# A change to a kernel

A Trainium2 kernel in raw Bass. Each change is traced through the code before it is run; then its result is given, and at the end why.

## The inputs

From the reference program:

~~~python
kernel_name = 'mk_cond_seq_d2_seqx_r8_2f1e09'
~~~

The reference program's inputs, by name, type and shape:

~~~text
x: float32 [16, 128, 128]
cond_1024: float32 [16, 128]
mask_BxS_bf0: bool [16, 128]
mask_BxSxSx11_ik0: int32 [16, 128, 128, 11]
L0_cond_w_adaln1: float32 [256, 128]
L0_cond_b_adaln1: float32 [256]
L0_cond_w_adaln2: float32 [256, 128]
L0_cond_b_adaln2: float32 [256]
L0_cond_wq: float32 [128, 128]
L0_cond_bq: float32 [128]
L0_cond_wk: float32 [128, 128]
L0_cond_bk: float32 [128]
L0_cond_wv: float32 [128, 128]
L0_cond_bv: float32 [128]
L0_cond_wo: float32 [128, 128]
L0_cond_bo: float32 [128]
L0_cond_w1: float32 [512, 128]
L0_cond_b1: float32 [512]
L0_cond_w2: float32 [128, 512]
L0_cond_b2: float32 [128]
L1_cond_W_self: float32 [128, 256]
L1_cond_b_self: float32 [128]
L1_cond_w_bias: float32 [11]
L1_cond_b_bias: float32 []
L1_cond_Wq: float32 [2, 128, 128]
L1_cond_bq: float32 [2, 128]
L1_cond_Wk: float32 [2, 128, 128]
L1_cond_bk: float32 [2, 128]
L1_cond_Wout: float32 [2, 16, 8, 128]
L1_cond_bout: float32 [2, 128]
~~~

## The kernel

This version passes the check below. Parts that the changes do not touch are left out, as marked.

~~~python
from contextlib import ExitStack
import numpy as np
import concourse.bass as bass
from concourse import mybir
ALU = mybir.AluOpType
ACT = mybir.ActivationFunctionType
AX = mybir.AxisListType
F32 = mybir.dt.float32
BF16 = mybir.dt.bfloat16
I32 = mybir.dt.int32
U8 = mybir.dt.uint8
P = 128
B = 16
NH = 16
HD = 8
MC = 4
GB = 4
NG = B // GB
GT = GB * P
M = 20
L = 11
HC = 6
CHUNK_HEAD = (0, 6, 10)
CHUNK_NEW = (0, 0, 2)
ROWS = HC * M
QK_SCALE = float(1.0 / np.sqrt(HD))
EPS = 1e-5
NEG = -9000000000000000.0
MASKED = -1e30
Q_PARTS = (0, 0, 1, 1, 0, 2)
K_PARTS = (0, 1, 0, 1, 2, 0)
ROW_MASK = len(Q_PARTS) * HD
ROW_NEGMAX = ROW_MASK + 1
ROWS_S = ROW_NEGMAX
ROWS_ST = ROW_NEGMAX + 3
N_STACK = 2 * len(Q_PARTS) + 2
W_NAMES = (("wq", P), ("wk", P), ("wv", P), ("wa1", 2 * P), ("cond", B), ("wa2", 2 * P), ("ws", 2 * P),
           ("wo", P), ("w1", MC * P), ("w2", MC * P), ("gq", 2 * P), ("gk", 2 * P), ("gout", 6 * HC * HD))
W_AT = {}
# ... lines 40 to 43 left out
W_COLS = _n
W_FIRST = W_AT["wo"]
V_NAMES = (("bq", 1), ("bk", 1), ("bv", 1), ("bo", 0), ("ba1", 2), ("ba2", 2), ("bself", 1), ("b1", MC),
           ("b2", 1), ("gbq", 2), ("gbk", 2), ("gbout", 2))
V_AT = {}
# ... lines 49 to 52 left out
V_COLS = _n
def build(nc, x, wall, vecs, bo_row, edge_w, mask_cols, mask_row, adj, out):
    with ExitStack() as ctx:
        def sb(name, shape, dt=F32):
            return ctx.enter_context(nc.sbuf_tensor(name, shape, dt))
        def sem(name):
            return ctx.enter_context(nc.semaphore(name))
        psum = ctx.enter_context(nc.psum_tensor("psum", [P, 8, 512], F32))
# ... lines 61 to 66 left out
        mask_neg = sb("mask_neg", [1, B * P], BF16)
        keep = sb("keep", [P, B])
        ident = sb("ident", [P, P])
        ident_bf = sb("ident_bf", [P, P], BF16)
        ones_bf = sb("ones_bf", [4, B * P], BF16)
        ones_col = sb("ones_col", [P, B])
        head_mask = sb("head_mask", [P, NH])
        chunk_mask = sb("chunk_mask", [ROWS, HC * HD])
        batch_mask = sb("batch_mask", [B, B * P])
        minus_half = sb("minus_half", [P, GB])
        bq_scaled = sb("bq_scaled", [P, 1])
        gbq_scaled = sb("gbq_scaled", [P, 2])
        bself_bout = sb("bself_bout", [P, 1])
        ada = sb("ada", [P, 4, B])
        q_vec = sb("q_vec", [B, P])
        x_all = sb("x_all", [P, B, P])
        v_mem = sb("v_mem", [P, B * NH * (HD + 1)])
        v_aug = v_mem[:].rearrange("p (b h d) -> p b h d", b=B, h=NH)
        parts_mem = sb("parts_mem", [P, 3 * 2 * B * P], BF16)
        parts = parts_mem[:].rearrange("p (a s t) -> p a s t", a=3, s=2)
        attn_all = sb("attn_all", [P, B, P])
        x1T_all = parts_mem[:].bitcast(F32)[:, 0:B * P]
        feat_all = parts_mem[:].bitcast(F32)[:, B * P:3 * B * P].rearrange("p (a t) -> p a t", a=2)
        sfT_all = v_mem[:, 0:B * P]
        stats = sb("stats", [P, GB, 6])
        mean_var = sb("mean_var", [P, GB, 2])
# ... lines 93 to 95 left out
        norm_mem = sb("norm_mem", [P, 2 * GT])
        split_mem = sb("split_mem", [P, 4 * GT])
        xn = norm_mem[:, 0:GT].rearrange("p (b d) -> p b d", b=GB)
        nT = norm_mem[:, GT:2 * GT]
        qk32 = split_mem[:, 0:2 * GT].rearrange("p (s t) -> p s t", s=2)
        rest = split_mem[:, 2 * GT:4 * GT].rearrange("p (s t) -> p s t", s=2)
        stack_mem = sb("stack_mem", [P, 2 * GB * NH * P], BF16)
        q_stack, k_stack = (stack_mem[0:64, n * GB * NH * P:(n + 1) * GB * NH * P].rearrange(
            "p (b h t) -> p b h t", b=GB, h=NH) for n in range(2))
        row_max = sb("row_max", [P, NH])
        neg_all = sb("neg_all", [P, P], BF16)
        neg_parts = neg_all[:, 0:3 * NH].rearrange("p (a h) -> p a h", a=3)
        neg_rest = sb("neg_rest", [P, NH])
        neg_rows = sb("neg_rows", [3 * NH, 2, P], BF16)
        probs_mem = sb("probs_mem", [P, 4 * 512])
        probsT = probs_mem[:].rearrange("p (c t) -> p c t", c=4)
        v_fixed = sb("v_fixed", [P, GB, NH, HD + 1])
        o_rows = sb("o_rows", [P, 2, 512])
        den_inv = sb("den_inv", [P, NH])
        attn_g, x_bo, x1, xn2 = (split_mem[:, n * GT:(n + 1) * GT].rearrange("p (b d) -> p b d", b=GB)
                                 for n in range(4))
        attnT = norm_mem[:, 0:GT]
        n2T = norm_mem[:, GT:2 * GT]
        hT = probs_mem[:].rearrange("p (c t) -> p c t", c=MC)
        nonzero = sb("nonzero", [B, GT])
        adj_int = sb("adj_int", [P, B * M * L], I32)
        adj_f = sb("adj_f", [P, B * M * L])
        edge_bias = sb("edge_bias", [P, 2, B * M])
        edge_sum = sb("edge_sum", [P, 2, B * M])
        edge_keep = sb("edge_keep", [P, 2, B * M])
        feat = sb("feat", [P, GB, 2, P])
        key_feat = sb("key_feat", [P, GB, HC, M])
        gqT = sb("gqT", [P, GB, 2, P])
        gkT = sb("gkT", [P, GB, 2, M])
        HM = NH * M
        graph_mem = stack_mem[:].bitcast(F32)
        k_blocks = graph_mem[:, 0:8 * HM].rearrange("p (b d n) -> p b d n", b=GB, d=2)
        gw = graph_mem[:, 8 * HM:12 * HM].rearrange("p (b d n) -> p b d n", b=2, d=2)
        aff = graph_mem[:, 12 * HM:16 * HM].rearrange("p (b d n) -> p b d n", b=2, d=2)
        aff_b = graph_mem[:, 16 * HM:20 * HM].rearrange("p (b d n) -> p b d n", b=2, d=2)
        aff_max = sb("aff_max", [P, 2, 2, NH])
        aff_c = sb("aff_c", [P, 2, 2, NH * M])
        gwT = sb("gwT", [ROWS, 6 * P])
        v_blocks = sb("v_blocks", [ROWS, GB, 6, HC, HD + 1])
        gden_inv = sb("gden_inv", [P, 2 * NH])
        gout_d = sb("gout_d", [P, 2, 2, P])
        gout_sum = sb("gout_sum", [P, 2, P])
        g_pre = sb("g_pre", [P, P])
        y_all = attn_all
        names = """x_loaded w_loaded wrest_loaded small_loaded ones_made ident_made ident_bf_made masks_made
            head_mask_a chunk_mask_a chunk_mask_b batch_mask_a batch_mask_b keep_made mask_neg_made bias_made condT_in ada_ready ada_done qvec_ready bank6_read
            stack_ones_in
            ln1_stats ln1_mv ln1_eps ln1_rstd xn_ready xT_ready nT_ready q_ready k_ready v_ready qk_copied v_done
            keep_col split_hi split_r split_mid split_done
            s_ready max_done neg_zeroed neg_hi neg_r neg_mid neg_done neg_turned neg_copied st_ready exp_done pv_done
# ... lines 151 to 156 left out
            gw_turned gwT_done feat_copied key_feat_copied vb_ready vblk_done gpv_ready fT_ready gden_done
            gnorm_done gsum_done gpre_done y_done""".split()
        s = {n: sem(n) for n in names}
        stack_in = [sem(f"stack_in{j}") for j in range(GB)]
        negmax_in = [sem(f"negmax_in{j}") for j in range(GB)]
        out_done = [sem(f"out_done{j}") for j in range(GB)]
        def W(name, n=P, at=0):
            return w[:, W_AT[name] + at:W_AT[name] + at + n]
        def V(name, n=1, at=0):
            return vec[:, V_AT[name] + at:V_AT[name] + at + n]
        def bank(k):
            return psum[:, k, :]
        def group(t, g):
            return t[:, bass.ts(g, GT)]
        def known(b):
            return isinstance(b, int)
        def reuse(eng, semaphore, value, b, first):
            if not known(b) or b >= first:
                eng.wait_ge(semaphore, value)
        block = ctx.enter_context(nc.Block())
        @block.sync
        def _(sp):
            sp.dma_start(x_all[:, 0:GB, :], x[0:GB].rearrange("b t d -> t b d")).then_inc(s["x_loaded"], 16)
            sp.dma_start(w[:, 0:W_FIRST], wall[:, 0:W_FIRST]).then_inc(s["w_loaded"], 16)
            sp.dma_start(x_all[:, GB:, :], x[GB:].rearrange("b t d -> t b d")).then_inc(s["x_loaded"], 16)
            sp.dma_start(w[:, W_FIRST:], wall[:, W_FIRST:]).then_inc(s["wrest_loaded"], 16)
            sp.wait_ge(s["ones_made"], 1)
            for j in range(GB):
                sp.dma_start(q_stack[ROW_MASK:ROW_MASK + 1, j], ones_bf[0:1, :]).then_inc(s["stack_ones_in"], 16)
                sp.dma_start(k_stack[ROW_NEGMAX:ROW_NEGMAX + 3, j], ones_bf[0:3, :]).then_inc(s["stack_ones_in"], 16)
            sp.wait_ge(s["mask_neg_made"], 1)
            sp.wait_ge(s["keep_col"], 1)
            def stack(g, j):
                b = GB * g + j
                sp.wait_ge(s["split_done"], g + 1)
                reuse(sp, s["pv_done"], 4 * (b - GB) + 4, b, GB)
                for side, buf, which in ((0, q_stack, Q_PARTS), (1, k_stack, K_PARTS)):
                    for n, part in enumerate(which):
                        sp.dma_start(buf[n * HD:(n + 1) * HD, j], parts[:, part, side, bass.ts(b, P)]).then_inc(
                            stack_in[j], 16)
                sp.dma_start(k_stack[ROW_MASK:ROW_MASK + 1, j],
                             mask_neg[0:1, bass.ts(b, P)].unsqueeze(1).to_broadcast([1, NH, P])).then_inc(
                                 stack_in[j], 16)
                sp.dma_start(v_fixed[:, j], v_aug[:, bass.ds(b, 1)].rearrange("p b h d -> p (b h) d")).then_inc(
                    stack_in[j], 16)
            def negmax(g, j):
                b = GB * g + j
                sp.wait_ge(s["neg_copied"], b + 1)
                sp.dma_start(q_stack[ROW_NEGMAX:ROW_NEGMAX + 3, j], neg_rows[:, j % 2, :]).then_inc(negmax_in[j], 16)
            stack(0, 0)
            stack(0, 1)
            for j in range(GB):
                if j >= 1:
                    negmax(0, j - 1)
                stack((j + 2) // GB, (j + 2) % GB)
            with sp.Fori(1, NG - 1) as g:
                for j in range(GB):
                    negmax(g - (j == 0), (j - 1) % GB)
                    stack(g + (j + 2) // GB, (j + 2) % GB)
            for j in range(GB):
                negmax(NG - 1 - (j == 0), (j - 1) % GB)
                if j + 2 < GB:
                    stack(NG - 1, j + 2)
            negmax(NG - 1, GB - 1)
            with sp.Fori(0, NG) as g:
                for j in range(GB):
                    b = GB * g + j
                    sp.wait_ge(s["y_done"], b + 1)
                    sp.dma_start(out[bass.ds(b, 1)].rearrange("b t d -> t b d"), y_all[:, bass.ds(b, 1), :]).then_inc(out_done[j], 16)
            for j in range(GB):
                sp.wait_ge(out_done[j], 16 * NG)
        @block.gpsimd
        def _(pool):
            nc.gpsimd.memset(ones_bf[:], 1.0).then_inc(s["ones_made"], 1)
            nc.gpsimd.memset(ident[:], 0.0).then_inc(s["ident_made"], 1)
            pool.wait_ge(s["ident_made"], 1)
            nc.gpsimd.affine_select(out=ident[:], in_=ident[:], compare_op=ALU.not_equal, fill=1.0, base=0,
                                    pattern=[[-1, P]], channel_multiplier=1).then_inc(s["ident_made"], 1)
            nc.gpsimd.memset(minus_half[:], -0.5).then_inc(s["masks_made"], 1)
            pool.wait_ge(s["ident_made"], 2)
            nc.gpsimd.tensor_copy(ident_bf[:], ident[:]).then_inc(s["ident_bf_made"], 1)
            nc.gpsimd.memset(neg_all[:], 0.0).then_inc(s["neg_zeroed"], 1)
            pool.wait_ge(s["masks_made"], 1)
            def rstd_of(eps_sem, rstd_sem, g):
                pool.wait_ge(eps_sem, g + 1)
                nc.gpsimd.tensor_tensor(rstd[:], var_eps[:], minus_half[:], ALU.pow).then_inc(rstd_sem, 1)
            with pool.Fori(0, NG) as g:
                rstd_of(s["ln1_eps"], s["ln1_rstd"], g)
            pool.wait_ge(s["keep_made"], 1)
            nc.gpsimd.tensor_copy(v_aug[:, :, :, HD], keep[:].unsqueeze(2).to_broadcast([P, B, NH])).then_inc(
                s["keep_col"], 1)
            nc.gpsimd.memset(head_mask[:], 1.0).then_inc(s["head_mask_a"], 1)
            nc.gpsimd.memset(chunk_mask[:], 1.0).then_inc(s["chunk_mask_a"], 1)
            nc.gpsimd.memset(batch_mask[:], 1.0).then_inc(s["batch_mask_a"], 1)
            nc.gpsimd.memset(ones_col[:], 1.0).then_inc(s["masks_made"], 1)
            def band(t, sem_a, width, pattern):
                pool.wait_ge(sem_a, 1)
                lo = [[-width * n if n else 0, c] for n, c in pattern]
                nc.gpsimd.affine_select(out=t, in_=t, compare_op=ALU.is_ge, fill=0.0, base=0,
                                        pattern=lo, channel_multiplier=1).then_inc(sem_a, 1)
                pool.wait_ge(sem_a, 2)
                hi = [[width * n if n else 0, c] for n, c in pattern]
                nc.gpsimd.affine_select(out=t, in_=t, compare_op=ALU.is_ge, fill=0.0, base=width - 1,
                                        pattern=hi, channel_multiplier=-1).then_inc(s["masks_made"], 1)
            band(head_mask[:], s["head_mask_a"], HD, [[1, NH]])
            band(chunk_mask[:].rearrange("p (h d) -> p h d", h=HC), s["chunk_mask_a"], M, [[1, HC], [0, HD]])
            band(batch_mask[:].rearrange("p (b t) -> p b t", b=B), s["batch_mask_a"], 1, [[1, B], [0, P]])
            pool.wait_ge(s["masks_made"], 5)
            for j in range(GB):
                nc.gpsimd.tensor_copy(
                    v_blocks[:, j, :, :, HD],
                    chunk_mask[:].rearrange("p (h d) -> p h d", h=HC)[:, :, 0].unsqueeze(1).to_broadcast([ROWS, 6, HC])
                ).then_inc(s["masks_made"], 1)
            for d in range(2):
                if d:
                    pool.wait_ge(s["edge_bias_done"], d)
                pool.dma_start(adj_int[:], adj[d]).then_inc(s["adj_loaded"], 16)
                pool.wait_ge(s["adj_loaded"], 16 * (d + 1))
                if d:
                    pool.wait_ge(s["edge_sum_done"], d)
                nc.gpsimd.tensor_copy(adj_f[:], adj_int[:]).then_inc(s["adj_cast"], 1)
                pool.wait_ge(s["adj_cast"], d + 1)
                nc.gpsimd.tensor_tensor(
                    adj_int[:].bitcast(F32).rearrange("p (e l) -> p e l", l=L), adj_f[:].rearrange("p (e l) -> p e l", l=L),
                    edge_all[:, 0:L].unsqueeze(1).to_broadcast([P, B * M, L]), ALU.mult).then_inc(s["edge_prod"], 1)
            def fixed_copies(g):
                pool.wait_ge(s["norm_done"], GB * g + GB)
                reuse(pool, s["attn_turned"], g, g, 1)
                nc.gpsimd.tensor_copy(attn_g, attn_all[:, bass.ts(g, GB), :]).then_inc(s["attn_g_ready"], 1)
                reuse(pool, s["x1_ready"], g, g, 1)
                nc.gpsimd.tensor_tensor(x_bo, x_all[:, bass.ts(g, GB), :],
# ... lines 288 to 307 left out
            def sum_directions(b, j):
                pool.wait_ge(s["gnorm_done"], b + 1)
                reuse(pool, s["gpre_done"], b - 1, b, 2)
                nc.gpsimd.tensor_tensor(gout_sum[:, j % 2], gout_d[:, j % 2, 0], gout_d[:, j % 2, 1], ALU.add).then_inc(s["gsum_done"], 1)
# ... lines 312 to 328 left out
        def _(act):
            act.dma_start(vec[:], vecs).then_inc(s["small_loaded"], 16)
            act.dma_start(mask_c[:], mask_cols).then_inc(s["small_loaded"], 16)
            act.dma_start(mask_r[:], mask_row).then_inc(s["small_loaded"], 16)
            act.dma_start(bo_all[:], bo_row.to_broadcast([P, P])).then_inc(s["small_loaded"], 16)
            act.dma_start(edge_all[:], edge_w.to_broadcast([P, L + 1])).then_inc(s["small_loaded"], 16)
            act.wait_ge(s["ada_done"], 4)
            act.wait_ge(s["bias_made"], 3)
            def project_in(g):
                act.wait_ge(s["xT_ready"], g + 1)
                for j in range(GB):
                    nc.scalar.activation(nT[:, bass.ts(j, P)], psum[:, 0, bass.ts(j, P)], ACT.Identity,
                                         scale=ada[:, 0, bass.ds(g * GB + j, 1)],
                                         bias=ada[:, 1, bass.ds(g * GB + j, 1)]).then_inc(s["nT_ready"], 1)
                act.wait_ge(s["q_ready"], g + 1)
                reuse(act, s["split_r"], g, g, 1)
                nc.scalar.activation(qk32[:, 0, :], bank(1), ACT.Identity, scale=QK_SCALE, bias=bq_scaled[:]).then_inc(s["qk_copied"], 1)
                act.wait_ge(s["k_ready"], g + 1)
                nc.scalar.activation(qk32[:, 1, :], bank(2), ACT.Identity, bias=V("bk")).then_inc(s["qk_copied"], 1)
            project_in(0)
            with act.Fori(1, NG) as g:
                project_in(g)
            def exp(b, c):
                quad = 4 * b + c
                act.wait_ge(s["st_ready"], quad + 1)
                reuse(act, s["pv_done"], quad - 3, b, 1)
                nc.scalar.activation(probsT[:, c, :], bank(6 + c % 2), ACT.Exp).then_inc(s["exp_done"], 1)
            def copy_negmax(b, j):
                act.wait_ge(s["neg_turned"], b + 1)
                if known(b):
                    if b >= 2:
                        act.wait_ge(negmax_in[(j - 2) % GB], 16 * ((b - 2) // GB + 1))
                nc.scalar.copy(neg_rows[:, j % 2, :], bank(1)[0:3 * NH, 0:P // 2].bitcast(BF16)).then_inc(s["neg_copied"], 1)
            def copy_values(b, j):
                act.wait_ge(s["pv_done"], 4 * b + 4)
                reuse(act, s["o_turned"], b - 1, b, 2)
                nc.scalar.copy(o_rows[:, j % 2, :], bank(3 * (j % 2))).then_inc(s["o_copied"], 1)
            def act_step(g, j):
                b = GB * g + j
# ... lines 368 to 370 left out
                if not known(g) or 3 <= b < B + 3:
                    copy_values(b - 3, (j - 3) % GB)
                if not known(g) or 1 <= b <= B:
                    if not known(g):
                        act.wait_ge(negmax_in[(j - 3) % GB], 16 * (g + (1 if j >= 3 else 0)))
                    copy_negmax(b - 1, (j - 1) % GB)
                if not known(g) or 2 <= b < B + 2:
                    exp(b - 2, 2)
                    exp(b - 2, 3)
# ... lines 380 to 386 left out
            def attn_out(g):
                act.wait_ge(s["attn_turned"], g + 1)
                reuse(act, s["wo_ready"], g, g, 1)
                nc.scalar.activation(attnT, bank(0), ACT.Identity, bias=V("bv")).then_inc(s["attnT_ready"], 1)
# ... lines 391 to 397 left out
            def gelu(g, c):
                act.wait_ge(s["h_ready"], MC * g + c + 1)
                nc.scalar.activation(hT[:, c, :], bank(4 + c % 2), ACT.Gelu, bias=V("b1", 1, c)).then_inc(s["gelu_ready"], 1)
            def self_features(g):
                act.wait_ge(s["sf_ready"], g + 1)
                nc.scalar.activation(group(sfT_all, g), bank(6), ACT.Identity, bias=V("bself")).then_inc(s["sfT_done"], 1)
                nc.scalar.activation(feat_all[:, 1, bass.ts(g, GT)], bank(6), ACT.Identity, bias=bself_bout[:]).then_inc(s["bank6_read"], 1)
# ... lines 405 to 424 left out
            def copies(b, j):
                reuse(act, s["fT_ready"], b - GB + 1, b, GB)
                nc.scalar.copy(feat[:, j], feat_all[:, :, bass.ts(b, P)]).then_inc(s["feat_copied"], 1)
                reuse(act, s["vb_ready"], b - GB + 1, b, GB)
                nc.scalar.copy(key_feat[:, j], sfT_all[:, bass.ds(b * P, M)].unsqueeze(1).to_broadcast([P, HC, M])
                                      ).then_inc(s["key_feat_copied"], 1)
            def graph_exp(b, j):
                act.wait_ge(s["aff_centred"], b + 1)
                reuse(act, s["gw_turned"], b - 1, b, 2)
                nc.scalar.activation(gw[:, j % 2], aff_c[:, j % 2], ACT.Exp).then_inc(s["gw_ready"], 1)
            def graph_weights(b, j):
                act.wait_ge(s["gw_turned"], b + 1)
                reuse(act, s["gpv_ready"], b, b, 1)
                nc.scalar.copy(gwT[:].rearrange("p (d t) -> p d t", d=2),
                               psum[0:ROWS, 3:5, 0:3 * P]).then_inc(s["gwT_done"], 1)
            def graph_act_step(g, j):
                b = GB * g + j
                if not known(g) or 2 <= b < B + 2:
                    graph_exp(b - 2, (j - 2) % GB)
                if not known(g) or b < B:
                    copies(b, j)
                if not known(g) or 2 <= b < B + 2:
                    graph_weights(b - 2, (j - 2) % GB)
                if not known(g) or b + 2 < B:
                    queries_and_keys(b + 2, (j + 2) % GB)
# ... lines 450 to 460 left out
        def _(dve):
# ... lines 462 to 477 left out
            def normalise(dst, src, ready_sem):
                for j in range(GB):
                    nc.vector.tensor_scalar(dst[:, j, :], src(j), mean_var[:, j, 0:1], rstd[:, j:j + 1],
                                            ALU.subtract, ALU.mult).then_inc(ready_sem, 1)
            def batch_of_x(g, j):
                return x_all[:, bass.ds(g * GB + j, 1), :].rearrange("p b d -> p (b d)")
            def ln1(g):
                dve.wait_ge(s["x_loaded"], 32)
                layer_stats(lambda j: batch_of_x(g, j), s["ln1_stats"], s["ln1_mv"], s["ln1_eps"], g)
                dve.wait_ge(s["ln1_rstd"], g + 1)
                reuse(dve, s["xT_ready"], g, g, 1)
                normalise(xn, lambda j: batch_of_x(g, j), s["xn_ready"])
# ... lines 490 to 518 left out
            def quad_max(b, c):
                dve.wait_ge(s["s_ready"], 4 * b + c + 1)
                nc.vector.tensor_reduce(row_max[:, 4 * c:4 * c + 4], bank(4 + c % 2).rearrange("p (h k) -> p h k", h=4),
                                        AX.X, ALU.max).then_inc(s["max_done"], 1)
# ... lines 523 to 542 left out
            def edge_total(d):
                dve.wait_ge(s["adj_cast"], d + 1)
                nc.vector.tensor_reduce(edge_sum[:, d, :], adj_f[:].rearrange("p (e l) -> p e l", l=L),
                                        AX.X, ALU.add).then_inc(s["edge_sum_done"], 1)
            def edge_weighted(d):
                dve.wait_ge(s["edge_prod"], d + 1)
                nc.vector.tensor_reduce(edge_bias[:, d, :], adj_int[:].bitcast(F32).rearrange("p (e l) -> p e l", l=L),
                                        AX.X, ALU.add).then_inc(s["edge_bias_done"], 1)
# ... lines 551 to 612 left out
            def key_blocks(b, j):
                dve.wait_ge(s["gqT_done"], 4 * b + 4)
                reuse(dve, s["aff_ready"], b - GB + 1, b, GB)
                nc.vector.tensor_tensor(
                    k_blocks[:, j].rearrange("p d (h m) -> p d h m", h=NH),
                    gkT[:, j].unsqueeze(2).to_broadcast([P, 2, NH, M]),
                    head_mask[:].unsqueeze(1).unsqueeze(3).to_broadcast([P, 2, NH, M]), ALU.mult).then_inc(s["kblk_done"], 1)
            def mask_aff(b, j):
                dve.wait_ge(s["aff_ready"], b + 1)
# ... lines 622 to 627 left out
            def max_aff(b, j):
                dve.wait_ge(s["aff_biased"], 2 * b + 2)
                reuse(dve, s["aff_centred"], b - 1, b, 2)
                nc.vector.tensor_reduce(aff_max[:, j % 2].rearrange("p d h -> p (d h)"),
                                        aff_b[:, j % 2].rearrange("p d (h m) -> p (d h) m", h=NH), AX.X, ALU.max).then_inc(s["aff_maxed"], 1)
            def value_blocks(b, j):
                dve.wait_ge(s["vb_ready"], b + 1)
                reuse(dve, s["gpv_ready"], b - GB + 1, b, GB)
                nc.vector.tensor_tensor(
                    v_blocks[:, j, :, :, 0:HD], psum[0:ROWS, 2, 0:6 * HC * HD].rearrange("p (k h d) -> p k h d", k=6, h=HC),
                    chunk_mask[:].rearrange("p (h d) -> p h d", h=HC).unsqueeze(1).to_broadcast([ROWS, 6, HC, HD]), ALU.mult
                ).then_inc(s["vblk_done"], 1)
            def graph_normalise(b, j):
                dve.wait_ge(s["gpv_ready"], b + 1)
                o = bank(5)[:, 0:2 * NH * (HD + 1)].rearrange("p (h d) -> p h d", h=2 * NH)
                nc.vector.reciprocal(gden_inv[:], o[:, :, HD]).then_inc(s["gden_done"], 1)
                dve.wait_ge(s["gden_done"], b + 1)
                reuse(dve, s["gsum_done"], b - 1, b, 2)
                nc.vector.tensor_tensor(gout_d[:, j % 2].rearrange("p d (h e) -> p (d h) e", h=NH), o[:, :, 0:HD],
                                        gden_inv[:].unsqueeze(2).to_broadcast([P, 2 * NH, HD]), ALU.mult).then_inc(
                                            s["gnorm_done"], 1)
            def finish(b, j):
                dve.wait_ge(s["gsum_done"], b + 1)
                dve.wait_ge(s["fT_ready"], b + 1)
                nc.vector.tensor_tensor(g_pre[:], bank(1)[:, P:2 * P], gout_sum[:, j % 2], ALU.add).then_inc(s["gpre_done"], 1)
                dve.wait_ge(s["gpre_done"], b + 1)
                nc.vector.scalar_tensor_tensor(y_all[:, bass.ds(b, 1), :].rearrange("p b d -> p (b d)"), g_pre[:], 0.0, bank(1)[:, 0:P], ALU.max, ALU.add).then_inc(
                    s["y_done"], 1)
            def graph_dve_step(g, j):
                b = GB * g + j
                if not known(g) or 1 <= b <= B:
                    mask_aff(b - 1, (j - 1) % GB)
                if not known(g) or 4 <= b < B + 4:
                    graph_normalise(b - 4, j)
                if not known(g) or b + 1 < B:
                    key_blocks(b + 1, (j + 1) % GB)
                if not known(g) or 1 <= b <= B:
                    max_aff(b - 1, (j - 1) % GB)
                if not known(g) or 2 <= b < B + 2:
                    value_blocks(b - 2, (j - 2) % GB)
                if not known(g) or 5 <= b < B + 5:
                    finish(b - 5, (j - 5) % GB)
            dve.wait_ge(s["masks_made"], 5 + GB)
            key_blocks(0, 0)
            for j in range(2 * GB):
                graph_dve_step(j // GB, j % GB)
# ... lines 674 to 679 left out
        def _(pe):
            def mm(dst, lhsT, rhs, start=True, stop=True):
                return nc.tensor.matmul(dst, lhsT, rhs, start=start, stop=stop)
            pe.wait_ge(s["w_loaded"], 16)
            for n in range(4):
                mm(bank(7)[:, n * B:(n + 1) * B], W(("wa1", "wa2")[n // 2], P, n % 2 * P), W("cond", B)).then_inc(s["ada_ready"], 1)
            mm(psum[0:B, 6, 0:P], W("cond", B), W("ws", P, P)).then_inc(s["qvec_ready"], 1)
            pe.wait_ge(s["ident_made"], 2)
            def project_in(g):
                pe.wait_ge(s["xn_ready"], GB * g + GB)
                for j in range(GB):
                    t = nc.tensor.transpose(bank(0)[:, j * P:(j + 1) * P], xn[:, j, :], ident[:])
                t.then_inc(s["xT_ready"], 1)
                pe.wait_ge(s["nT_ready"], GB * g + GB)
                reuse(pe, s["qk_copied"], 2 * g, g, 1)
                mm(bank(1), W("wq"), nT).then_inc(s["q_ready"], 1)
                mm(bank(2), W("wk"), nT).then_inc(s["k_ready"], 1)
                reuse(pe, s["v_done"], GB * g, g, 1)
                for j in range(GB):
                    t = mm(bank(3)[:, j * P:(j + 1) * P], nT[:, j * P:(j + 1) * P], W("wv"))
                t.then_inc(s["v_ready"], 1)
            project_in(0)
            with pe.Fori(1, NG) as g:
                project_in(g)
            def scores(g, j, c):
                quad = 4 * (GB * g + j) + c
                if c == 0:
                    pe.wait_ge(stack_in[j], 16 * N_STACK * (g + 1))
                reuse(pe, s["max_done"], quad - 1, quad, 2)
                for n in range(4):
                    h = 4 * c + n
                    t = mm(bank(4 + c % 2)[:, n * P:(n + 1) * P], q_stack[0:ROWS_S, j, h, :], k_stack[0:ROWS_S, j, h, :])
                t.then_inc(s["s_ready"], 1)
            def turn_negmax(b):
                pe.wait_ge(s["neg_done"], b + 1)
                reuse(pe, s["neg_copied"], b, b, 1)
                nc.tensor.transpose(bank(1)[:, 0:P // 2].bitcast(BF16), neg_all[:], ident_bf[:]).then_inc(s["neg_turned"], 1)
            def scores_T(g, j, c):
                quad = 4 * (GB * g + j) + c
                if c == 0:
                    pe.wait_ge(negmax_in[j], 16 * (g + 1))
                reuse(pe, s["exp_done"], quad - 1, quad, 2)
                for n in range(4):
                    h = 4 * c + n
                    t = mm(bank(6 + c % 2)[:, n * P:(n + 1) * P], k_stack[0:ROWS_ST, j, h, :], q_stack[0:ROWS_ST, j, h, :])
                t.then_inc(s["st_ready"], 1)
            def weighted_values(b, j, c):
                pe.wait_ge(s["exp_done"], 4 * b + c + 1)
                if c == 0:
                    reuse(pe, s["o_copied"], b - 1, b, 2)
                for n in range(4):
                    t = mm(psum[32 * n:32 * n + HD + 1, 3 * (j % 2), c * P:(c + 1) * P], v_fixed[:, j, 4 * c + n, :],
                           probsT[:, c, n * P:(n + 1) * P])
                t.then_inc(s["pv_done"], 1)
            def turn_values(b, j):
                pe.wait_ge(s["o_copied"], b + 1)
                reuse(pe, s["norm_done"], b, b, 1)
                for c in range(4):
                    t = nc.tensor.transpose(bank(2)[:, c * P:(c + 1) * P], o_rows[:, j % 2, c * P:(c + 1) * P], ident[:])
                t.then_inc(s["o_turned"], 1)
            def pe_step(g, j):
                b = GB * g + j
                for c in range(4):
                    if not known(g) or b < B:
                        scores(g, j, c)
                    if c == 1 and (not known(g) or 1 <= b <= B):
                        turn_negmax(b - 1)
                    if not known(g) or 2 <= b < B + 2:
                        scores_T(g - (j < 2), (j - 2) % GB, c)
                    if c == 0:
                        if not known(g) or 3 <= b < B + 3:
                            weighted_values(b - 3, (j - 3) % GB, 3)
                    elif not known(g) or 2 <= b < B + 2:
                        weighted_values(b - 2, (j - 2) % GB, c - 1)
                if not known(g) or 3 <= b < B + 3:
                    turn_values(b - 3, (j - 3) % GB)
            pe.wait_ge(s["stack_ones_in"], 16 * 2 * GB)
            pe.wait_ge(s["ident_bf_made"], 1)
            pe.wait_ge(s["keep_col"], 1)
            pe.wait_ge(s["v_done"], B)
            pe.wait_ge(s["o_zeroed"], 2)
            for j in range(GB):
                pe_step(0, j)
# ... lines 763 to 768 left out
            pe.wait_ge(s["norm_done"], B)
            pe.wait_ge(s["neg_copied"], B)
            pe.wait_ge(s["max_done"], 4 * B)
            pe.wait_ge(s["exp_done"], 4 * B)
            pe.wait_ge(s["masks_made"], 5 + GB)
            def turn_attn(g):
                pe.wait_ge(s["attn_g_ready"], g + 1)
                reuse(pe, s["attnT_ready"], g, g, 1)
                for j in range(GB):
                    t = nc.tensor.transpose(bank(0)[:, j * P:(j + 1) * P], attn_g[:, j, :], ident[:])
                t.then_inc(s["attn_turned"], 1)
            def project(g):
                pe.wait_ge(s["attnT_ready"], g + 1)
                reuse(pe, s["x1_ready"], g, g, 1)
                for j in range(GB):
                    t = mm(bank(1)[:, j * P:(j + 1) * P], attnT[:, j * P:(j + 1) * P], W("wo"))
                t.then_inc(s["wo_ready"], 1)
# ... lines 786 to 856 left out
            def graph_values(b, j):
# ... lines 858 to 860 left out
                for d in range(2):
                    for c in range(3):
                        first = CHUNK_NEW[c]
                        at = (d * NH + CHUNK_HEAD[c] + first) * (HD + 1)
                        n = (HC - first) * (HD + 1)
                        t = mm(bank(5)[:, at:at + n], gwT[:, (d * 3 + c) * P:(d * 3 + c + 1) * P],
                               v_blocks[:, j, 3 * d + c, first:, :].rearrange("p h d -> p (h d)"))
                t.then_inc(s["gpv_ready"], 1)
            def turn_features(b, j):
                pe.wait_ge(s["feat_copied"], b + 1)
                reuse(pe, s["y_done"], b, b, 1)
                for n in range(2):
                    t = nc.tensor.transpose(bank(1)[:, n * P:(n + 1) * P], feat[:, j, n, :], ident[:])
                t.then_inc(s["fT_ready"], 1)
# ... lines 875 to 882 left out
            def value_projection(b, j):
                pe.wait_ge(s["key_feat_copied"], b + 1)
                reuse(pe, s["vblk_done"], b, b, 1)
                mm(psum[0:ROWS, 2, 0:6 * HC * HD], key_feat[:, j].rearrange("p h m -> p (h m)"),
                   W("gout", 6 * HC * HD)).then_inc(s["vb_ready"], 1)
            def graph_pe_step(g, j):
                b = GB * g + j
# ... lines 890 to 910 left out
def kernel(**inputs):
    import concourse.bacc as bacc
    from concourse.bass_utils import run_bass_kernel_spmd
    def a(name):
        return np.asarray(inputs[name])
    def dh(v):
        return v.reshape(NH, HD, *v.shape[1:]).swapaxes(0, 1).reshape(v.shape)
# ... lines 918 to 947 left out
    for name in arrays:
        v = arrays[name] = np.ascontiguousarray(arrays[name])
        args.append(nc.dram_tensor(f"in_{name}", v.shape, mybir.dt.from_np(v.dtype), kind="ExternalInput").ap())
    out = nc.dram_tensor("out_y", (B, P, P), F32, kind="ExternalOutput").ap()
# ... lines 952 to 955 left out
~~~

## The check

Each version is built for the chip and then run in the instruction-level simulator with its race detector on. The run must end, and the outputs must be finite and agree with the reference within bounds. A version can fail by a data race, a semaphore race, a deadlock, NaN or inf, wrong values, a read of memory that it has not written, or a refusal by the build. The simulator fills memory that was never written with NaN and refuses most reads of bytes that still belong to an earlier tile.

## Change 1, to the kernel above

~~~diff
--- before.py
+++ after.py
@@ -33,7 +33,7 @@
 ROW_NEGMAX = ROW_MASK + 1
 ROWS_S = ROW_NEGMAX
 ROWS_ST = ROW_NEGMAX + 3
-N_STACK = 2 * len(Q_PARTS) + 2
+N_STACK = 2 * len(Q_PARTS) + 1
 W_NAMES = (("wq", P), ("wk", P), ("wv", P), ("wa1", 2 * P), ("cond", B), ("wa2", 2 * P), ("ws", 2 * P),
            ("wo", P), ("w1", MC * P), ("w2", MC * P), ("gq", 2 * P), ("gk", 2 * P), ("gout", 6 * HC * HD))
 W_AT = {}
@@ -68,11 +68,11 @@
         keep = sb("keep", [P, B])
         ident = sb("ident", [P, P])
         ident_bf = sb("ident_bf", [P, P], BF16)
-        ones_bf = sb("ones_bf", [4, B * P], BF16)
         ones_col = sb("ones_col", [P, B])
         head_mask = sb("head_mask", [P, NH])
         chunk_mask = sb("chunk_mask", [ROWS, HC * HD])
         batch_mask = sb("batch_mask", [B, B * P])
+        ones_bf = batch_mask[0:3, 0:NH * P // 2].bitcast(BF16)
         minus_half = sb("minus_half", [P, GB])
         bq_scaled = sb("bq_scaled", [P, 1])
         gbq_scaled = sb("gbq_scaled", [P, 2])
@@ -82,11 +82,8 @@
         x_all = sb("x_all", [P, B, P])
         v_mem = sb("v_mem", [P, B * NH * (HD + 1)])
         v_aug = v_mem[:].rearrange("p (b h d) -> p b h d", b=B, h=NH)
-        parts_mem = sb("parts_mem", [P, 3 * 2 * B * P], BF16)
-        parts = parts_mem[:].rearrange("p (a s t) -> p a s t", a=3, s=2)
+        parts = sb("parts", [P, 3, 2, B * P], BF16)
         attn_all = sb("attn_all", [P, B, P])
-        x1T_all = parts_mem[:].bitcast(F32)[:, 0:B * P]
-        feat_all = parts_mem[:].bitcast(F32)[:, B * P:3 * B * P].rearrange("p (a t) -> p a t", a=2)
         sfT_all = v_mem[:, 0:B * P]
         stats = sb("stats", [P, GB, 6])
         mean_var = sb("mean_var", [P, GB, 2])
@@ -99,9 +96,11 @@
         nT = norm_mem[:, GT:2 * GT]
         qk32 = split_mem[:, 0:2 * GT].rearrange("p (s t) -> p s t", s=2)
         rest = split_mem[:, 2 * GT:4 * GT].rearrange("p (s t) -> p s t", s=2)
-        stack_mem = sb("stack_mem", [P, 2 * GB * NH * P], BF16)
-        q_stack, k_stack = (stack_mem[0:64, n * GB * NH * P:(n + 1) * GB * NH * P].rearrange(
-            "p (b h t) -> p b h t", b=GB, h=NH) for n in range(2))
+        SIDE = 2 * NH * GT
+        stack_mem = sb("stack_mem", [P, 2 * SIDE], BF16)
+        q_all, k_all = stack_mem[0:ROWS_ST, 0:SIDE], stack_mem[0:ROWS_ST, SIDE:2 * SIDE]
+        q_stack, k_stack = (t.rearrange("p (g h j t) -> p g h j t", g=2, h=NH, j=GB) for t in (q_all, k_all))
+        late_mem = stack_mem[:].bitcast(F32)
         row_max = sb("row_max", [P, NH])
         neg_all = sb("neg_all", [P, P], BF16)
         neg_parts = neg_all[:, 0:3 * NH].rearrange("p (a h) -> p a h", a=3)
@@ -110,12 +109,14 @@
         probs_mem = sb("probs_mem", [P, 4 * 512])
         probsT = probs_mem[:].rearrange("p (c t) -> p c t", c=4)
         v_fixed = sb("v_fixed", [P, GB, NH, HD + 1])
-        o_rows = sb("o_rows", [P, 2, 512])
+        o_rows = norm_mem[:].rearrange("p (j t) -> p j t", j=2)
         den_inv = sb("den_inv", [P, NH])
         attn_g, x_bo, x1, xn2 = (split_mem[:, n * GT:(n + 1) * GT].rearrange("p (b d) -> p b d", b=GB)
                                  for n in range(4))
         attnT = norm_mem[:, 0:GT]
         n2T = norm_mem[:, GT:2 * GT]
+        x1T_all = late_mem[:, 0:B * P]
+        feat_all = late_mem[:, B * P:3 * B * P].rearrange("p (a t) -> p a t", a=2)
         hT = probs_mem[:].rearrange("p (c t) -> p c t", c=MC)
         nonzero = sb("nonzero", [B, GT])
         adj_int = sb("adj_int", [P, B * M * L], I32)
@@ -123,28 +124,29 @@
         edge_bias = sb("edge_bias", [P, 2, B * M])
         edge_sum = sb("edge_sum", [P, 2, B * M])
         edge_keep = sb("edge_keep", [P, 2, B * M])
-        feat = sb("feat", [P, GB, 2, P])
-        key_feat = sb("key_feat", [P, GB, HC, M])
-        gqT = sb("gqT", [P, GB, 2, P])
-        gkT = sb("gkT", [P, GB, 2, M])
         HM = NH * M
-        graph_mem = stack_mem[:].bitcast(F32)
+        graph_mem = late_mem[:, 3 * B * P:]
         k_blocks = graph_mem[:, 0:8 * HM].rearrange("p (b d n) -> p b d n", b=GB, d=2)
         gw = graph_mem[:, 8 * HM:12 * HM].rearrange("p (b d n) -> p b d n", b=2, d=2)
         aff = graph_mem[:, 12 * HM:16 * HM].rearrange("p (b d n) -> p b d n", b=2, d=2)
         aff_b = graph_mem[:, 16 * HM:20 * HM].rearrange("p (b d n) -> p b d n", b=2, d=2)
+        aff_c = graph_mem[:, 20 * HM:24 * HM].rearrange("p (b d n) -> p b d n", b=2, d=2)
+        feat = graph_mem[:, 24 * HM:24 * HM + GB * 2 * P].rearrange("p (b n t) -> p b n t", b=GB, n=2)
+        at = 24 * HM + GB * 2 * P
+        gqT = graph_mem[:, at:at + GB * 2 * P].rearrange("p (b d t) -> p b d t", b=GB, d=2)
+        gkT = graph_mem[:, at + GB * 2 * P:at + GB * 2 * (P + M)].rearrange("p (b d m) -> p b d m", b=GB, d=2)
+        key_feat = split_mem[:, 0:GB * HC * M].rearrange("p (b h m) -> p b h m", b=GB, h=HC)
         aff_max = sb("aff_max", [P, 2, 2, NH])
-        aff_c = sb("aff_c", [P, 2, 2, NH * M])
-        gwT = sb("gwT", [ROWS, 6 * P])
-        v_blocks = sb("v_blocks", [ROWS, GB, 6, HC, HD + 1])
+        gwT = probs_mem[0:ROWS, 0:6 * P]
+        v_blocks = sb("v_blocks", [ROWS, 2, 6, HC, HD + 1])
         gden_inv = sb("gden_inv", [P, 2 * NH])
-        gout_d = sb("gout_d", [P, 2, 2, P])
-        gout_sum = sb("gout_sum", [P, 2, P])
+        gout_d = probs_mem[:, 6 * P:10 * P].rearrange("p (b d f) -> p b d f", b=2, d=2)
+        gout_sum = split_mem[:, 4 * P:6 * P].rearrange("p (b f) -> p b f", b=2)
         g_pre = sb("g_pre", [P, P])
         y_all = attn_all
         names = """x_loaded w_loaded wrest_loaded small_loaded ones_made ident_made ident_bf_made masks_made
             head_mask_a chunk_mask_a chunk_mask_b batch_mask_a batch_mask_b keep_made mask_neg_made bias_made condT_in ada_ready ada_done qvec_ready bank6_read
-            stack_ones_in
+            stack_in stack_ones_in v_fixed_in
             ln1_stats ln1_mv ln1_eps ln1_rstd xn_ready xT_ready nT_ready q_ready k_ready v_ready qk_copied v_done
             keep_col split_hi split_r split_mid split_done
             s_ready max_done neg_zeroed neg_hi neg_r neg_mid neg_done neg_turned neg_copied st_ready exp_done pv_done
@@ -157,7 +159,6 @@
             gw_turned gwT_done feat_copied key_feat_copied vb_ready vblk_done gpv_ready fT_ready gden_done
             gnorm_done gsum_done gpre_done y_done""".split()
         s = {n: sem(n) for n in names}
-        stack_in = [sem(f"stack_in{j}") for j in range(GB)]
         negmax_in = [sem(f"negmax_in{j}") for j in range(GB)]
         out_done = [sem(f"out_done{j}") for j in range(GB)]
         def W(name, n=P, at=0):
@@ -181,43 +182,24 @@
             sp.dma_start(x_all[:, GB:, :], x[GB:].rearrange("b t d -> t b d")).then_inc(s["x_loaded"], 16)
             sp.dma_start(w[:, W_FIRST:], wall[:, W_FIRST:]).then_inc(s["wrest_loaded"], 16)
             sp.wait_ge(s["ones_made"], 1)
-            for j in range(GB):
-                sp.dma_start(q_stack[ROW_MASK:ROW_MASK + 1, j], ones_bf[0:1, :]).then_inc(s["stack_ones_in"], 16)
-                sp.dma_start(k_stack[ROW_NEGMAX:ROW_NEGMAX + 3, j], ones_bf[0:3, :]).then_inc(s["stack_ones_in"], 16)
+            for t, row, n in ((q_all, ROW_MASK, 1), (k_all, ROW_NEGMAX, 3)):
+                sp.dma_start(t[row:row + n].rearrange("r (a t) -> r a t", t=NH * P),
+                             ones_bf[0:n].unsqueeze(1).to_broadcast([n, SIDE // (NH * P), NH * P])).then_inc(
+                                 s["stack_ones_in"], 16)
             sp.wait_ge(s["mask_neg_made"], 1)
-            sp.wait_ge(s["keep_col"], 1)
-            def stack(g, j):
-                b = GB * g + j
+            def stack(g):
                 sp.wait_ge(s["split_done"], g + 1)
-                reuse(sp, s["pv_done"], 4 * (b - GB) + 4, b, GB)
-                for side, buf, which in ((0, q_stack, Q_PARTS), (1, k_stack, K_PARTS)):
+                reuse(sp, s["st_ready"], 4 * GB * (g - 1), g, 2)
+                for buf, side, which in ((q_stack, 0, Q_PARTS), (k_stack, 1, K_PARTS)):
                     for n, part in enumerate(which):
-                        sp.dma_start(buf[n * HD:(n + 1) * HD, j], parts[:, part, side, bass.ts(b, P)]).then_inc(
-                            stack_in[j], 16)
-                sp.dma_start(k_stack[ROW_MASK:ROW_MASK + 1, j],
-                             mask_neg[0:1, bass.ts(b, P)].unsqueeze(1).to_broadcast([1, NH, P])).then_inc(
-                                 stack_in[j], 16)
-                sp.dma_start(v_fixed[:, j], v_aug[:, bass.ds(b, 1)].rearrange("p b h d -> p (b h) d")).then_inc(
-                    stack_in[j], 16)
-            def negmax(g, j):
-                b = GB * g + j
-                sp.wait_ge(s["neg_copied"], b + 1)
-                sp.dma_start(q_stack[ROW_NEGMAX:ROW_NEGMAX + 3, j], neg_rows[:, j % 2, :]).then_inc(negmax_in[j], 16)
-            stack(0, 0)
-            stack(0, 1)
-            for j in range(GB):
-                if j >= 1:
-                    negmax(0, j - 1)
-                stack((j + 2) // GB, (j + 2) % GB)
-            with sp.Fori(1, NG - 1) as g:
-                for j in range(GB):
-                    negmax(g - (j == 0), (j - 1) % GB)
-                    stack(g + (j + 2) // GB, (j + 2) % GB)
-            for j in range(GB):
-                negmax(NG - 1 - (j == 0), (j - 1) % GB)
-                if j + 2 < GB:
-                    stack(NG - 1, j + 2)
-            negmax(NG - 1, GB - 1)
+                        sp.dma_start(buf[n * HD:(n + 1) * HD, bass.ds(g & 1, 1)].rearrange("r g h j t -> r (g h) (j t)"),
+                                     parts[:, part, side, bass.ts(g, GT)]).then_inc(s["stack_in"], 16)
+                sp.dma_start(k_stack[ROW_MASK:ROW_MASK + 1, bass.ds(g & 1, 1)].rearrange("r g h j t -> r (g h) (j t)"),
+                             group(mask_neg, g).unsqueeze(1).to_broadcast([1, NH, GT])).then_inc(s["stack_in"], 16)
+            stack(0)
+            stack(1)
+            with sp.Fori(2, NG) as g:
+                stack(g)
             with sp.Fori(0, NG) as g:
                 for j in range(GB):
                     b = GB * g + j
@@ -227,7 +209,7 @@
                 sp.wait_ge(out_done[j], 16 * NG)
         @block.gpsimd
         def _(pool):
-            nc.gpsimd.memset(ones_bf[:], 1.0).then_inc(s["ones_made"], 1)
+            nc.gpsimd.memset(ones_bf, 1.0).then_inc(s["ones_made"], 1)
             nc.gpsimd.memset(ident[:], 0.0).then_inc(s["ident_made"], 1)
             pool.wait_ge(s["ident_made"], 1)
             nc.gpsimd.affine_select(out=ident[:], in_=ident[:], compare_op=ALU.not_equal, fill=1.0, base=0,
@@ -247,6 +229,7 @@
                 s["keep_col"], 1)
             nc.gpsimd.memset(head_mask[:], 1.0).then_inc(s["head_mask_a"], 1)
             nc.gpsimd.memset(chunk_mask[:], 1.0).then_inc(s["chunk_mask_a"], 1)
+            pool.wait_ge(s["stack_ones_in"], 16 * 2)
             nc.gpsimd.memset(batch_mask[:], 1.0).then_inc(s["batch_mask_a"], 1)
             nc.gpsimd.memset(ones_col[:], 1.0).then_inc(s["masks_made"], 1)
             def band(t, sem_a, width, pattern):
@@ -262,7 +245,7 @@
             band(chunk_mask[:].rearrange("p (h d) -> p h d", h=HC), s["chunk_mask_a"], M, [[1, HC], [0, HD]])
             band(batch_mask[:].rearrange("p (b t) -> p b t", b=B), s["batch_mask_a"], 1, [[1, B], [0, P]])
             pool.wait_ge(s["masks_made"], 5)
-            for j in range(GB):
+            for j in range(2):
                 nc.gpsimd.tensor_copy(
                     v_blocks[:, j, :, :, HD],
                     chunk_mask[:].rearrange("p (h d) -> p h d", h=HC)[:, :, 0].unsqueeze(1).to_broadcast([ROWS, 6, HC])
@@ -348,17 +331,25 @@
             project_in(0)
             with act.Fori(1, NG) as g:
                 project_in(g)
+            def fix_values(b, j):
+                reuse(act, s["pv_done"], 4 * (b - GB) + 4, b, GB)
+                act.wait_ge(s["v_done"], B)
+                act.wait_ge(s["keep_col"], 1)
+                nc.scalar.copy(v_fixed[:, j], v_aug[:, bass.ds(b, 1)].rearrange("p b h d -> p (b h) d")).then_inc(
+                    s["v_fixed_in"], 1)
             def exp(b, c):
                 quad = 4 * b + c
                 act.wait_ge(s["st_ready"], quad + 1)
                 reuse(act, s["pv_done"], quad - 3, b, 1)
                 nc.scalar.activation(probsT[:, c, :], bank(6 + c % 2), ACT.Exp).then_inc(s["exp_done"], 1)
-            def copy_negmax(b, j):
+            def copy_negmax(g, j):
+                b = GB * g + j
                 act.wait_ge(s["neg_turned"], b + 1)
-                if known(b):
-                    if b >= 2:
-                        act.wait_ge(negmax_in[(j - 2) % GB], 16 * ((b - 2) // GB + 1))
+                if not known(g) or b >= 2:
+                    act.wait_ge(negmax_in[(j - 2) % GB], 16 * (g + (j >= 2)))
                 nc.scalar.copy(neg_rows[:, j % 2, :], bank(1)[0:3 * NH, 0:P // 2].bitcast(BF16)).then_inc(s["neg_copied"], 1)
+                act.wait_ge(s["neg_copied"], b + 1)
+                act.dma_start(q_stack[ROW_NEGMAX:ROW_NEGMAX + 3, bass.ds(g & 1, 1), :, j, :].rearrange("r g h t -> r (g h) t"), neg_rows[:, j % 2, :]).then_inc(negmax_in[j], 16)
             def copy_values(b, j):
                 act.wait_ge(s["pv_done"], 4 * b + 4)
                 reuse(act, s["o_turned"], b - 1, b, 2)
@@ -371,9 +362,8 @@
                 if not known(g) or 3 <= b < B + 3:
                     copy_values(b - 3, (j - 3) % GB)
                 if not known(g) or 1 <= b <= B:
-                    if not known(g):
-                        act.wait_ge(negmax_in[(j - 3) % GB], 16 * (g + (1 if j >= 3 else 0)))
-                    copy_negmax(b - 1, (j - 1) % GB)
+                    fix_values(b - 1, (j - 1) % GB)
+                    copy_negmax(g - (j == 0), (j - 1) % GB)
                 if not known(g) or 2 <= b < B + 2:
                     exp(b - 2, 2)
                     exp(b - 2, 3)
@@ -435,7 +425,7 @@
             def graph_weights(b, j):
                 act.wait_ge(s["gw_turned"], b + 1)
                 reuse(act, s["gpv_ready"], b, b, 1)
-                nc.scalar.copy(gwT[:].rearrange("p (d t) -> p d t", d=2),
+                nc.scalar.copy(gwT.rearrange("p (d t) -> p d t", d=2),
                                psum[0:ROWS, 3:5, 0:3 * P]).then_inc(s["gwT_done"], 1)
             def graph_act_step(g, j):
                 b = GB * g + j
@@ -632,9 +622,9 @@
                                         aff_b[:, j % 2].rearrange("p d (h m) -> p (d h) m", h=NH), AX.X, ALU.max).then_inc(s["aff_maxed"], 1)
             def value_blocks(b, j):
                 dve.wait_ge(s["vb_ready"], b + 1)
-                reuse(dve, s["gpv_ready"], b - GB + 1, b, GB)
+                reuse(dve, s["gpv_ready"], b - 1, b, 2)
                 nc.vector.tensor_tensor(
-                    v_blocks[:, j, :, :, 0:HD], psum[0:ROWS, 2, 0:6 * HC * HD].rearrange("p (k h d) -> p k h d", k=6, h=HC),
+                    v_blocks[:, j % 2, :, :, 0:HD], psum[0:ROWS, 2, 0:6 * HC * HD].rearrange("p (k h d) -> p k h d", k=6, h=HC),
                     chunk_mask[:].rearrange("p (h d) -> p h d", h=HC).unsqueeze(1).to_broadcast([ROWS, 6, HC, HD]), ALU.mult
                 ).then_inc(s["vblk_done"], 1)
             def graph_normalise(b, j):
@@ -667,7 +657,7 @@
                     value_blocks(b - 2, (j - 2) % GB)
                 if not known(g) or 5 <= b < B + 5:
                     finish(b - 5, (j - 5) % GB)
-            dve.wait_ge(s["masks_made"], 5 + GB)
+            dve.wait_ge(s["masks_made"], 5 + 2)
             key_blocks(0, 0)
             for j in range(2 * GB):
                 graph_dve_step(j // GB, j % GB)
@@ -701,14 +691,16 @@
             project_in(0)
             with pe.Fori(1, NG) as g:
                 project_in(g)
+            def stacked(t, rows, g, j, h):
+                return t[0:rows, bass.ds(g & 1, 1), h, j, :].rearrange("r g t -> r (g t)")
             def scores(g, j, c):
                 quad = 4 * (GB * g + j) + c
-                if c == 0:
-                    pe.wait_ge(stack_in[j], 16 * N_STACK * (g + 1))
+                if c == 0 and j == 0:
+                    pe.wait_ge(s["stack_in"], 16 * N_STACK * (g + 1))
                 reuse(pe, s["max_done"], quad - 1, quad, 2)
                 for n in range(4):
                     h = 4 * c + n
-                    t = mm(bank(4 + c % 2)[:, n * P:(n + 1) * P], q_stack[0:ROWS_S, j, h, :], k_stack[0:ROWS_S, j, h, :])
+                    t = mm(bank(4 + c % 2)[:, n * P:(n + 1) * P], stacked(q_stack, ROWS_S, g, j, h), stacked(k_stack, ROWS_S, g, j, h))
                 t.then_inc(s["s_ready"], 1)
             def turn_negmax(b):
                 pe.wait_ge(s["neg_done"], b + 1)
@@ -721,11 +713,12 @@
                 reuse(pe, s["exp_done"], quad - 1, quad, 2)
                 for n in range(4):
                     h = 4 * c + n
-                    t = mm(bank(6 + c % 2)[:, n * P:(n + 1) * P], k_stack[0:ROWS_ST, j, h, :], q_stack[0:ROWS_ST, j, h, :])
+                    t = mm(bank(6 + c % 2)[:, n * P:(n + 1) * P], stacked(k_stack, ROWS_ST, g, j, h), stacked(q_stack, ROWS_ST, g, j, h))
                 t.then_inc(s["st_ready"], 1)
             def weighted_values(b, j, c):
                 pe.wait_ge(s["exp_done"], 4 * b + c + 1)
                 if c == 0:
+                    pe.wait_ge(s["v_fixed_in"], b + 1)
                     reuse(pe, s["o_copied"], b - 1, b, 2)
                 for n in range(4):
                     t = mm(psum[32 * n:32 * n + HD + 1, 3 * (j % 2), c * P:(c + 1) * P], v_fixed[:, j, 4 * c + n, :],
@@ -753,10 +746,8 @@
                         weighted_values(b - 2, (j - 2) % GB, c - 1)
                 if not known(g) or 3 <= b < B + 3:
                     turn_values(b - 3, (j - 3) % GB)
-            pe.wait_ge(s["stack_ones_in"], 16 * 2 * GB)
+            pe.wait_ge(s["stack_ones_in"], 16 * 2)
             pe.wait_ge(s["ident_bf_made"], 1)
-            pe.wait_ge(s["keep_col"], 1)
-            pe.wait_ge(s["v_done"], B)
             pe.wait_ge(s["o_zeroed"], 2)
             for j in range(GB):
                 pe_step(0, j)
@@ -770,7 +761,7 @@
             pe.wait_ge(s["neg_copied"], B)
             pe.wait_ge(s["max_done"], 4 * B)
             pe.wait_ge(s["exp_done"], 4 * B)
-            pe.wait_ge(s["masks_made"], 5 + GB)
+            pe.wait_ge(s["masks_made"], 5 + 2)
             def turn_attn(g):
                 pe.wait_ge(s["attn_g_ready"], g + 1)
                 reuse(pe, s["attnT_ready"], g, g, 1)
@@ -864,7 +855,7 @@
                         at = (d * NH + CHUNK_HEAD[c] + first) * (HD + 1)
                         n = (HC - first) * (HD + 1)
                         t = mm(bank(5)[:, at:at + n], gwT[:, (d * 3 + c) * P:(d * 3 + c + 1) * P],
-                               v_blocks[:, j, 3 * d + c, first:, :].rearrange("p h d -> p (h d)"))
+                               v_blocks[:, j % 2, 3 * d + c, first:, :].rearrange("p h d -> p (h d)"))
                 t.then_inc(s["gpv_ready"], 1)
             def turn_features(b, j):
                 pe.wait_ge(s["feat_copied"], b + 1)
~~~

### Trace

1. The hunks, in order.
- `N_STACK` goes from 14 to 13.
- `ones_bf` becomes a bf16 view of `batch_mask`.
- `parts` loses its late aliases. `x1T_all` and `feat_all` move to `late_mem`.
- `stack_mem` doubles and holds two group slots, indexed by `g & 1`.
- `o_rows` and `attnT` share `norm_mem`.
- `aff_c`, `feat`, `gqT` and `gkT` move into `graph_mem`. `key_feat` and `gout_sum` move into `split_mem`, `gwT` and `gout_d` into `probs_mem`. `v_blocks` has 2 slots.
- `stack_in` becomes one semaphore, and `v_fixed_in` is new.
- SP: two DMAs of ones, and `stack(g)` for a whole group. The negmax DMA leaves SP.
- Pool: a wait on `stack_ones_in`, and two mask copies.
- ACT: `fix_values`, and a negmax DMA in `copy_negmax`.
- DVE: `v_blocks` indices and waits.
- PE: `stacked`, a single `stack_in` wait per group, a `v_fixed_in` wait. The waits on `keep_col` and `v_done` are dropped.

2. Count. `stack(g)` issues 6 + 6 DMAs and one mask DMA, so 13, and each adds 16. One group is 208, which agrees with `N_STACK = 13`.

3. Space. `stack_mem` grows from 32768 to 65536 bytes a partition.
- Removed: `ones_bf` 4096, `o_rows` 4096, `feat` 4096, `key_feat` 1920, `gqT` 4096, `gkT` 640, `aff_c` 5120, `gwT` 3072, half of `v_blocks` 2592, `gout_d` 2048, `gout_sum` 1024.
- That is 32800 against a growth of 32768, so the footprint shrinks by 32 bytes.

4. View bounds. `late_mem` has 16384 fp32 columns. `graph_mem` starts at 6144 and has 10240. With HM = 320, `feat` starts at 7680, `gqT` at 8704, `gkT` at 9728, ending at 9888. `key_feat` takes 480 of `split_mem`'s 2048 columns, `gout_sum` takes 512 to 767, `gout_d` takes 768 to 1279 of `probs_mem`, and `gwT` takes 0 to 767. All fit without overlap.

5. Ones. `batch_mask[0:3, 0:1024]` as bf16 gives 2048 columns. SIDE = 16384, so the broadcast is 8 times 2048. Can Pool overwrite the source early? `pool.wait_ge(s["stack_ones_in"], 16 * 2)` precedes the memset of `batch_mask`, and it waits for the full total of the two DMAs. That closes it.

6. Layout of a stack DMA. The destination is `[8, 16, 512]`, the source `[128, 512]`; both have 65536 elements, and source row d·16+h lands on row d, head h. The mask source is `[1, 16, 512]`. Matmul operands have 49 or 52 partitions from 0 and 128 contiguous columns. Both sides match.

7. Slot reuse by `stack`. For g = 2 the wait is `st_ready >= 16`, which is all of group 0's transposed scores; for g = 3 it is 32. In PE order these follow the plain scores of that group. The overwrite is guarded. Does it deadlock? PE reaches `scores(2, 0, 0)` at step 8, and `scores_T` of batch 3 is issued at step 5, so 16 arrives.

8. The new completion wait on the stack. SP executes `stack(0)` and then `stack(1)`. Between them stands only `sp.wait_ge(s["split_done"], g + 1)`; `reuse(..., g, 2)` skips groups 0 and 1. All 26 DMAs increment `s["stack_in"]`. PE waits `s["stack_in"] >= 208` before `scores(0, 0, 0)`. Can 208 be reached without all of group 0?
- Suppose twelve DMAs of group 0 have landed (192) and the thirteenth, the mask row, is incomplete. One DMA of `stack(1)` that lands gives 208.
- Nothing makes `stack(1)` wait for `stack_in`, nor for PE to have passed its wait. `split_done` counts only the preparation of `parts`, which can be ahead of the DMAs.
- Both groups are on SP's queue. Does that order them? The Trainium skill's DMA page says HWDGE completion is not FIFO per issuing engine, and that two DMAs in flight on one semaphore can satisfy a wait meant for the first. Issue order does not close the question.

9. Later trips. For g = 1 PE waits for 416. SP may issue `stack(2)` once `st_ready >= 16`. PE reaches `scores_T` of batch 3 at step 5, after it has passed the 416 wait at step 4. So group 2's increments come only after the wait for group 1. The same holds for `stack(3)` against 624: `st_ready >= 32` needs `scores_T` of batch 7 at step 9, after the wait at step 8. Only groups 0 and 1 overlap; the defect is the 208 wait. The former code had one semaphore for each `j`, and a following group's DMA on it was gated by `pv_done`, so it did not share in this way.

10. Negmax. ACT waits for its own copy through `neg_copied >= b + 1` before the DMA. The source is reused two batches later: at b = 4 it waits `negmax_in[2] >= 16`, batch 2's count. Each semaphore has one DMA in flight. The rows written, 49 to 51, are not read by `scores`, which stops at row 48.

11. `v_fixed`. `fix_values` waits for all `v_done`, `keep_col` and, from batch 4, `pv_done` of the slot's former user. PE waits `v_fixed_in >= b + 1`. This also covers bank 3, whose values DVE has read by `v_done >= B`. At b = 4 the reuse wait is 4, met by PE step 3, so no cycle appears.

12. Late aliases. ACT writes `feat_all` after `sf_ready`, which PE gives after all attention steps. `key_feat` overlaps only `attn_g`, whose transposes precede `attn_turned`. `gout_sum` follows DVE's `gnorm_done`, after DVE's own use of the `x_bo` area. `v_blocks` for b = 2 waits `gpv_ready >= 1`, the reader of slot 0. The bodies of `graph_values`, `x1_and_norm`, `act_step` and others are partly left out, and nothing is inferred from them.

13. Weighing. Shapes, space and the aliases close as far as printed. The fault on every schedule is the structure of step 8: the 208 wait can be met by increments of group 1 as well as group 0, with nothing ordering them. A possible consequence is PE reading rows that have not landed, but the race on the semaphore is the direct form. The forecast is a semaphore race on `stack_in`; what uncertainty remains is whether the detector credits queue order between the two groups.

Verdict before the run: it fails with a semaphore race (chance of passing: 17 in 100).

### Result

The version failed with a semaphore race.

~~~text
SemaphoreRace: PE (I-2354) waits for semaphore $121 stack_in >= 208, which can be met by SP (I-61) (incremented it to 16), SP (I-62) (incremented it to 32), SP (I-63) (incremented it to 48), SP (I-64) (incremented it to 64), SP (I-65) (incremented it to 80), SP (I-66) (incremented it to 96), SP (I-67) (incremented it to 112), SP (I-68) (incremented it to 128), SP (I-69) (incremented it to 144), SP (I-70) (incremented it to 160), SP (I-71) (incremented it to 176), SP (I-72) (incremented it to 192), SP (I-73) (incremented it to 208) and also by SP (I-75) (incremented it to 224), SP (I-76) (incremented it to 240), SP (I-77) (incremented it to 256), SP (I-78) (incremented it to 272), SP (I-79) (incremented it to 288), SP (I-80) (incremented it to 304), SP (I-81) (incremented it to 320), SP (I-82) (incremented it to 336), SP (I-83) (incremented it to 352), SP (I-84) (incremented it to 368), S
~~~

## Trying a fix

Step 8 found it: I-2354 is PE's wait for 208 on `stack_in`; I-61 to I-73 are group 0's thirteen DMAs and I-75 onwards, where the cut list continues, belong to `stack(1)`. SP must see 208 before issuing group 1.

~~~diff
--- before.py
+++ after.py
@@ -190,4 +190,5 @@
             def stack(g):
                 sp.wait_ge(s["split_done"], g + 1)
+                reuse(sp, s["stack_in"], 16 * N_STACK * g, g, 1)
                 reuse(sp, s["st_ready"], 4 * GB * (g - 1), g, 2)
                 for buf, side, which in ((q_stack, 0, Q_PARTS), (k_stack, 1, K_PARTS)):
~~~

Each group's increments now follow SP's wait for all earlier ones: 208 before group 1, 416 before group 2, 624 before group 3. PE's 208 can no longer count group 1. The wait needs only DMAs already issued, so it adds no cycle, and it takes no space or semaphore. What remains is a second fault behind the first, likely in an alias whose users are partly left out; the printed orders of those aliases close. Chance of passing: 82 in 100.

The patched version passed the check.

The patch cures the fault: group 1's increments now follow those that the 208 counts. It gives up the overlap of group 0's DMAs with group 1's; for groups 2 and 3 `st_ready` already gave that order. In "SP must see 208", "must" is too strong: a separate semaphore for group 1 would also do. The pass shows no hidden second fault, though the patched version was not run on a chip.

## Why change 1 failed

A later increment is safe if ordered after the wait or after the increments it counted; the Trainium skill's DMA page denies HWDGE completion in issue order. Before the change, `stack_in[j]` was separate per `j` and its next group waited for `pv_done`, behind PE's wait. That page's rule gives k = 8 where 128 source rows go to 8 destination rows, so the sequencer posts 8 without data: a chip could let PE read unlanded rows (not run).

The trace in hindsight. The forecast was right, and step 8 decided it. Step 9's restriction to groups 0 and 1 recounts correctly, as do the counts in steps 2 and 7. Step 12 is false where it says "`key_feat` overlaps only `attn_g`": its columns 0 to 479 of `split_mem` also lie in `qk32[:, 0]`, columns 0 to 511. Step 12's ordering of the aliases rests partly on left-out lines, as does step 11's claim on bank 3, so step 12's "nothing is inferred from them" is false too; the patched version's pass reports no fault there. The first result settles the doubt in step 13: the detector gives no credit for queue order between the two groups.

To carry over. When two batches of DMAs increment one cumulative semaphore and a wait counts only the earlier batch, check that the later batch's increments come after that wait or after all the increments that it counts. A wait that only protects source data does not ensure this, and one that protects a reused slot may skip the first two batches.
